# Exponentials of the transposed attention scores on the scalar engine: grouping of the per-head activations, with their semaphore waits and increments

A Trainium2 kernel in raw Bass, reviewed for correctness before it was run.

## The reference

~~~python
import numpy as np
import jax
import jax.numpy as jnp
def _softmax(x, axis=-1):
    return jax.nn.softmax(x, axis=axis)
def _gelu(x):
    return jax.nn.gelu(x, approximate=True)
def _silu(x):
    return jax.nn.silu(x)
def _sigmoid(x):
    return jax.nn.sigmoid(x)
def _layernorm(x, axis=-1, eps=1e-05):
    m = jnp.mean(x, axis=axis, keepdims=True)
    v = jnp.var(x, axis=axis, keepdims=True)
    return (x - m) / jnp.sqrt(v + eps)
def _scatter_add(tgt, idx, src, axis=0):
    return tgt.at[idx].add(src)
def _segment_sum(src, seg, n):
    return jax.ops.segment_sum(src, seg, n)
kernel_name = 'mk_recurrent_d2_jaxref_r4_1934f0'
def setup_inputs(seed: int=0):
    np.random.seed(seed)
    _w = jnp.asarray
    def _L0_attn_setup():
        import jax, jax.numpy as jnp
        import numpy as np
        B, T, D_IN, D_OUT, NH = (4, 512, 256, 256, 16)
        HD = D_OUT // NH
        SCALE = 1.0 / float(np.sqrt(HD))
        key = jax.random.key(seed)
        k1, k2, k3 = jax.random.split(key, 3)
        x = jax.random.normal(k1, (B, T, D_IN), dtype=jnp.float32)
        w_qkv = jax.random.normal(k2, (3 * D_OUT, D_IN), dtype=jnp.float32) / np.sqrt(D_IN)
        w_out = jax.random.normal(k3, (D_OUT, D_OUT), dtype=jnp.float32) / np.sqrt(D_OUT)
        return {'x': x, 'w_qkv': w_qkv, 'w_out': w_out}
    _L0_attn_in = _L0_attn_setup()
    def _L0_ffn_setup():
        import jax, jax.numpy as jnp
        import numpy as np
        DIM = 256
        HIDDEN = 768
        SCALE = 1.0 / 127.0
        def _dequant(w_int, dtype):
            return w_int.astype(dtype) * jnp.asarray(SCALE, dtype)
        key = jax.random.key(seed)
        k_x, k_g, k_u, k_d = jax.random.split(key, 4)
        x = jax.random.normal(k_x, (4, 512, DIM), dtype=jnp.float32)
        w_gate = jax.random.randint(k_g, (HIDDEN, DIM), -127, 128, dtype=jnp.int32)
        w_up = jax.random.randint(k_u, (HIDDEN, DIM), -127, 128, dtype=jnp.int32)
        w_down = jax.random.randint(k_d, (DIM, HIDDEN), -127, 128, dtype=jnp.int32)
        return {'x': x, 'w_gate': w_gate, 'w_up': w_up, 'w_down': w_down}
    _L0_ffn_in = _L0_ffn_setup()
    def _L1_attn_setup():
        import jax, jax.numpy as jnp
        import numpy as np
        from jax import lax
        D_MODEL = 256
        SEQ_LEN = 2048
        ORDER = 2
        BATCH = 2
        def _hyena_fwd(x, in_proj_w, in_proj_b, short_w, short_b, fw1, fb1, fw2, fb2, fw3, fb3, out_w, out_b):
            B, L, C = x.shape
            proj = (x @ in_proj_w + in_proj_b).reshape(B, L, C, ORDER + 1)
            v = proj[..., 0]
            x_branches = [proj[..., i] for i in range(1, ORDER + 1)]
            vc = v.transpose(0, 2, 1)
            vc = lax.conv_general_dilated(vc, short_w, window_strides=(1,), padding=((1, 1),), feature_group_count=C, dimension_numbers=('NCH', 'OIH', 'NCH'))
            v = (vc + short_b[None, :, None]).transpose(0, 2, 1)
            pos = jnp.linspace(0.0, 1.0, L, dtype=x.dtype)[:, None]
            h = jax.nn.gelu(pos @ fw1 + fb1, approximate=False)
            h = jax.nn.gelu(h @ fw2 + fb2, approximate=False)
            coefs = (h @ fw3 + fb3).reshape(L, C, ORDER)
            n = 2 * L
            v_fft = jnp.fft.rfft(v, n=n, axis=1)
            output = v
            for i in range(ORDER):
                h_fft = jnp.fft.rfft(coefs[:, :, i], n=n, axis=0)
                conv = jnp.fft.irfft(v_fft * h_fft[None], n=n, axis=1)[:, :L, :]
                output = x_branches[i] * conv
            return output @ out_w + out_b
        key = jax.random.key(seed)
        ks = jax.random.split(key, 16)
        s = 0.02
        return {'x': jax.random.normal(ks[0], (BATCH, SEQ_LEN, D_MODEL), jnp.float32), 'in_proj_w': jax.random.normal(ks[1], (D_MODEL, D_MODEL * (ORDER + 1)), jnp.float32) * s, 'in_proj_b': jax.random.normal(ks[2], (D_MODEL * (ORDER + 1),), jnp.float32) * s, 'short_w': jax.random.normal(ks[3], (D_MODEL, 1, 3), jnp.float32) * 0.5, 'short_b': jax.random.normal(ks[4], (D_MODEL,), jnp.float32) * s, 'fw1': jax.random.normal(ks[5], (1, 64), jnp.float32) * 0.5, 'fb1': jax.random.normal(ks[6], (64,), jnp.float32) * s, 'fw2': jax.random.normal(ks[7], (64, 128), jnp.float32) * 0.1, 'fb2': jax.random.normal(ks[8], (128,), jnp.float32) * s, 'fw3': jax.random.normal(ks[9], (128, D_MODEL * ORDER), jnp.float32) * 0.05, 'fb3': jax.random.normal(ks[10], (D_MODEL * ORDER,), jnp.float32) * s, 'out_w': jax.random.normal(ks[11], (D_MODEL, D_MODEL), jnp.float32) * s, 'out_b': jax.random.normal(ks[12], (D_MODEL,), jnp.float32) * s}
    _L1_attn_in = _L1_attn_setup()
    def _L1_ffn_setup():
        import jax, jax.numpy as jnp
        import numpy as np
        B, S, D, DO = (4, 512, 256, 256)
        E, K = (20, 2)
        key = jax.random.key(seed)
        ks = jax.random.split(key, 6)
        sc_d = 1.0 / np.sqrt(D)
        sc_h = 1.0 / np.sqrt(D // 4)
        return {'x': jax.random.normal(ks[0], (B, S, D), jnp.float32), 'wg1': jax.random.normal(ks[1], (D, D // 4), jnp.float32) * sc_d, 'bg1': jnp.zeros((D // 4,), jnp.float32), 'wg2': jax.random.normal(ks[2], (D // 4, 2 * E), jnp.float32) * sc_h, 'bg2': jnp.zeros((2 * E,), jnp.float32), 'We': jax.random.normal(ks[3], (E, D, DO), jnp.float32) * sc_d, 'be': jnp.zeros((E, DO), jnp.float32)}
    _L1_ffn_in = _L1_ffn_setup()
    _d = {'L0_attn_x': _L0_attn_in['x'], 'L0_attn_w_qkv': _L0_attn_in['w_qkv'], 'L0_attn_w_out': _L0_attn_in['w_out'], 'L0_ffn_w_gate': _L0_ffn_in['w_gate'], 'L0_ffn_w_up': _L0_ffn_in['w_up'], 'L0_ffn_w_down': _L0_ffn_in['w_down'], 'L1_attn_in_proj_w': _L1_attn_in['in_proj_w'], 'L1_attn_in_proj_b': _L1_attn_in['in_proj_b'], 'L1_attn_short_w': _L1_attn_in['short_w'], 'L1_attn_short_b': _L1_attn_in['short_b'], 'L1_attn_fw1': _L1_attn_in['fw1'], 'L1_attn_fb1': _L1_attn_in['fb1'], 'L1_attn_fw2': _L1_attn_in['fw2'], 'L1_attn_fb2': _L1_attn_in['fb2'], 'L1_attn_fw3': _L1_attn_in['fw3'], 'L1_attn_fb3': _L1_attn_in['fb3'], 'L1_attn_out_w': _L1_attn_in['out_w'], 'L1_attn_out_b': _L1_attn_in['out_b'], 'L1_ffn_wg1': _L1_ffn_in['wg1'], 'L1_ffn_bg1': _L1_ffn_in['bg1'], 'L1_ffn_wg2': _L1_ffn_in['wg2'], 'L1_ffn_bg2': _L1_ffn_in['bg2'], 'L1_ffn_We': _L1_ffn_in['We'], 'L1_ffn_be': _L1_ffn_in['be']}
    _x0 = _d['L0_attn_x']
    _d['L0_attn_x'] = jax.random.normal(jax.random.fold_in(jax.random.key(seed), 1), (8, 512, 256), dtype=_x0.dtype)
    del _x0
    return _d
def reference(L0_attn_x, L0_attn_w_qkv, L0_attn_w_out, L0_ffn_w_gate, L0_ffn_w_up, L0_ffn_w_down, L1_attn_in_proj_w, L1_attn_in_proj_b, L1_attn_short_w, L1_attn_short_b, L1_attn_fw1, L1_attn_fb1, L1_attn_fw2, L1_attn_fb2, L1_attn_fw3, L1_attn_fb3, L1_attn_out_w, L1_attn_out_b, L1_ffn_wg1, L1_ffn_bg1, L1_ffn_wg2, L1_ffn_bg2, L1_ffn_We, L1_ffn_be):
    def _L0_attn_ref(x, w_qkv, w_out):
        import jax, jax.numpy as jnp
        import numpy as np
        B, T, D_IN, D_OUT, NH = (4, 512, 256, 256, 16)
        HD = D_OUT // NH
        SCALE = 1.0 / float(np.sqrt(HD))
        b, t, _ = x.shape
        qkv = jnp.einsum('btd,ed->bte', x, w_qkv)
        qkv = qkv.reshape(b, t, 3, NH, HD)
        q, k, v = jnp.moveaxis(qkv, 2, 0)
        scores = jnp.einsum('bqhd,bkhd->bhqk', q, k) * SCALE
        causal_bias = (1.0 - jnp.tril(jnp.ones((t, t), dtype=x.dtype))) * -10000.0
        scores = scores + causal_bias
        attn = jax.nn.softmax(scores, axis=-1)
        out = jnp.einsum('bhqk,bkhd->bqhd', attn, v)
        out = out.reshape(b, t, D_OUT)
        return jnp.einsum('btd,ed->bte', out, w_out)
    def _L0_ffn_ref(x, w_gate, w_up, w_down):
        import jax, jax.numpy as jnp
        import numpy as np
        DIM = 256
        HIDDEN = 768
        SCALE = 1.0 / 127.0
        def _dequant(w_int, dtype):
            return w_int.astype(dtype) * jnp.asarray(SCALE, dtype)
        wg = _dequant(w_gate, x.dtype)
        wu = _dequant(w_up, x.dtype)
        wd = _dequant(w_down, x.dtype)
        gate = jnp.einsum('bsd,hd->bsh', x, wg)
        up = jnp.einsum('bsd,hd->bsh', x, wu)
        h = jax.nn.silu(gate) * up
        return jnp.einsum('bsh,dh->bsd', h, wd)
    def _L1_attn_ref(x, in_proj_w, in_proj_b, short_w, short_b, fw1, fb1, fw2, fb2, fw3, fb3, out_w, out_b):
        import jax, jax.numpy as jnp
        import numpy as np
        from jax import lax
        D_MODEL = 256
        SEQ_LEN = 2048
        ORDER = 2
        BATCH = 2
        def _hyena_fwd(x, in_proj_w, in_proj_b, short_w, short_b, fw1, fb1, fw2, fb2, fw3, fb3, out_w, out_b):
            B, L, C = x.shape
            proj = (x @ in_proj_w + in_proj_b).reshape(B, L, C, ORDER + 1)
            v = proj[..., 0]
            x_branches = [proj[..., i] for i in range(1, ORDER + 1)]
            vc = v.transpose(0, 2, 1)
            vc = lax.conv_general_dilated(vc, short_w, window_strides=(1,), padding=((1, 1),), feature_group_count=C, dimension_numbers=('NCH', 'OIH', 'NCH'))
            v = (vc + short_b[None, :, None]).transpose(0, 2, 1)
            pos = jnp.linspace(0.0, 1.0, L, dtype=x.dtype)[:, None]
            h = jax.nn.gelu(pos @ fw1 + fb1, approximate=False)
            h = jax.nn.gelu(h @ fw2 + fb2, approximate=False)
            coefs = (h @ fw3 + fb3).reshape(L, C, ORDER)
            n = 2 * L
            v_fft = jnp.fft.rfft(v, n=n, axis=1)
            output = v
            for i in range(ORDER):
                h_fft = jnp.fft.rfft(coefs[:, :, i], n=n, axis=0)
                conv = jnp.fft.irfft(v_fft * h_fft[None], n=n, axis=1)[:, :L, :]
                output = x_branches[i] * conv
            return output @ out_w + out_b
        return _hyena_fwd(x, in_proj_w, in_proj_b, short_w, short_b, fw1, fb1, fw2, fb2, fw3, fb3, out_w, out_b)
    def _L1_ffn_ref(x, wg1, bg1, wg2, bg2, We, be):
        import jax, jax.numpy as jnp
        import numpy as np
        B, S, D, DO = (4, 512, 256, 256)
        E, K = (20, 2)
        Bv, Sv, Dv = x.shape
        xf = x.reshape(-1, Dv)
        h = jax.nn.gelu(xf @ wg1 + bg1, approximate=False)
        logits = (xf @ 0.0 + (h @ wg2 + bg2))[:, :E] if False else (h @ wg2 + bg2)[:, :E]
        probs = jax.nn.softmax(logits, axis=-1)
        top_vals, top_idx = jax.lax.top_k(probs, K)
        N = xf.shape[0]
        gates = jnp.zeros((N, E), xf.dtype).at[jnp.arange(N)[:, None], top_idx].set(top_vals)
        def body(y, eb):
            We_e, be_e, g_e = eb
            return (y + g_e[:, None] * (xf @ We_e + be_e), None)
        y0 = jnp.zeros((N, be.shape[-1]), xf.dtype)
        y, _ = jax.lax.scan(body, y0, (We, be, gates.T))
        return y.reshape(Bv, Sv, -1)
    x = L0_attn_x
    xn = _layernorm(x, axis=-1)
    s = _L0_attn_ref(xn, L0_attn_w_qkv, L0_attn_w_out)
    g = _silu(_L0_ffn_ref(xn, L0_ffn_w_gate, L0_ffn_w_up, L0_ffn_w_down))
    x = x + s * g
    xn = _layernorm(x, axis=-1)
    s = _L1_attn_ref(xn, L1_attn_in_proj_w, L1_attn_in_proj_b, L1_attn_short_w, L1_attn_short_b, L1_attn_fw1, L1_attn_fb1, L1_attn_fw2, L1_attn_fb2, L1_attn_fw3, L1_attn_fb3, L1_attn_out_w, L1_attn_out_b)
    g = _silu(_L1_ffn_ref(xn, L1_ffn_wg1, L1_ffn_bg1, L1_ffn_wg2, L1_ffn_bg2, L1_ffn_We, L1_ffn_be))
    x = x + s * g
    return x
_drawn_inputs = setup_inputs
def setup_inputs(seed=0):
    import zlib
    import numpy as np
    out = dict(_drawn_inputs(seed))
    spreads = {'L1_ffn_bg1': (0.0, 0.1), 'L1_ffn_bg2': (0.0, 0.1), 'L1_ffn_be': (0.0, 0.1)}
    factors = {}
    for name, (base, spread) in spreads.items():
        noise = np.random.default_rng([zlib.crc32(name.encode()), seed]).standard_normal(out[name].shape)
        drawn = base * np.exp(spread * noise) if base else spread * noise
        out[name] = jnp.asarray(drawn.astype(out[name].dtype))
    for name, factor in factors.items():
        out[name] = (out[name] * factor).astype(out[name].dtype)
    return out
~~~

## The kernel before

This version passed the check below.

Parts that the change does not touch are left out, as marked.

~~~python
import math
import numpy as np
import concourse.bass as bass
from concourse import mybir
from contextlib import ExitStack
F32 = mybir.dt.float32
F32R = mybir.dt.float32r
F16 = mybir.dt.float16
I32 = mybir.dt.int32
U32 = mybir.dt.uint32
ALU = mybir.AluOpType
ACT = mybir.ActivationFunctionType
AX = mybir.AxisListType
P = 128
B, T, C = 8, 512, 256
NT = T // P
CC = C // P
NH, HD = 16, 16
NG, GH = 4, 4
SCALE = 1.0 / math.sqrt(HD)
FF = 768
NF = FF // P
QSCALE = 1.0 / 127.0
EPS = 1e-5
MASK = -10000.0 / SCALE
KS = 96
HG = 64
NE, TOPK = 20, 2
NBLK = B * T * TOPK // P + NE
CAP = B * T
NROWS = NE * CAP
FQ = 512
NQ = FQ // P
HI, LO = 0, 1
EARLY = 3
FIRST_HALF = 3
ZW = 448
M0 = 64
PAIRS = ((HI, HI), (HI, LO), (LO, HI))
Q_PARTS, K_PARTS = zip(*PAIRS)
# ... lines 41 to 44 left out
def program(nc, x, wqkvT, woutT, wguT, wdT, wg1, bg1, wg2, bg2, winT, bin_, short, wo2, bo2, fw1, fb1, fw2, fb2,
            fw3, fb3, We, be, ident_c, ramp_c, pos_c, dft_c, idft_c, out):
    x1_rows = nc.dram_tensor("x1_rows", (B, T, C), F32, kind="Internal").ap()
    xn2T_parts = nc.dram_tensor("xn2T_parts", (B, P, 2, CC, T), F32, kind="Internal").ap()
    qk_parts = nc.dram_tensor("qk_parts", (2, 2, P, 2, T), F32, kind="Internal").ap()
    slots_in = nc.dram_tensor("slots_in", (NROWS, C), F32, kind="Internal").ap()
    slots_out = nc.dram_tensor("slots_out", (NBLK * P, C), F32, kind="Internal").ap()
    ctx = ExitStack()
    with ctx:
        sem = lambda name: ctx.enter_context(nc.semaphore(name))
# ... lines 55 to 111 left out
        V = keep("V", [P, NT, NH, 2 * HD])
        G = keep("G", [P, NT, C])
# ... lines 114 to 150 left out
        wes_at = cursor[0]
        (PT,), e1 = share(("PT", [P, 2, GH, 1280], F32))
        (sil, h32, h), e2 = share(("sil", [P, 2, T], F32), ("h32", [P, 2, T], F32), ("h", [P, NF, 2, T], F32R))
        assert 4 * T * (4 + 2 * FIRST_HALF) <= 4 * GH * 1280
# ... lines 155 to 167 left out
        HN = at("HN", [P, 2, 2, C], Wqkv_at)
# ... lines 169 to 181 left out
        HA = at("HA", [P, 2, 2, C], Wgu_at + size(Fwd.shape, F32))
        HB = at("HB", [P, 2, 2, C], Wd_at)
# ... lines 184 to 206 left out
        Z = at("Z", [P, 2, NQ, C], st_at)
# ... lines 208 to 210 left out
        AHEAD, RING, HALF = 12, 6, 3
# ... lines 212 to 234 left out
        EACH = 4
        e_in = [sem(f"e_in{n}") for n in range(NE // EACH)]
        E_IN = 16 * (CC + 1)
        PS = ctx.enter_context(nc.psum_tensor("PS", [P, 8, T], F32))
# ... lines 239 to 248 left out
        U = {n: sem("u_" + n) for n in """xT_in win_in inv_in wo_in edges vx_ps vx_sb conv0 conv tr v2_hi v2_lo vf_ps vf_sb
# ... lines 250 to 253 left out
        PLAN_STEPS = 25
        SPECTRUM_BANK = {(0, 0): 0, (0, 1): 4, (1, 0): 6, (1, 1): 7}
# ... lines 256 to 269 left out
        ND = 20
# ... lines 271 to 280 left out
        X_BANK = (4, 5, 0, 1)
# ... lines 282 to 341 left out
        def first_tap(act, b):
            for m in range(CC):
                act.wait_ge(U["vx_sb"], 4 * b + m + 1)
                if m == 0:
                    at_least(act, U["tr"], b)
                    act.wait_ge(U["edges"], 2 if b > 0 else 1)
                act.activation(cv[:, 0, m, :], vt[:, m, 0:T], ACT.Identity, scale=shortc[:, m, 0:1],
                               bias=shortc[:, m, 3:4]).then_inc(U["conv0"], 1)
        def split_v_high(act, b):
# ... lines 351 to 434 left out
        FILTER_PARTS = 7
        EARLY_PIECES = 8
# ... lines 437 to 483 left out
        REST = 16 * 6
        names = """x_in ln_var ln_std ln_done tx xnT_hi xnT_lo qk_ps qk_hi qk_lo v_ps v_sb
            gu_ps silu_sb h32_sb h_hi h_lo h_lo_last down_ps g_sb ln2_var ln2_std ln2_done cnt counted counts_in ranked sent t2 xn2T_hi xn2T_lo hg_ps hg_sb
            lg_ps lg_in lge_sb x1_out xn2T_out xres_in unit maxed m_parts mt mrow_sb m_in st_ps
            exped masked pv ot_sb otr rinv_sb on_sb ont ont_0 ont_1 op y_sb x1_sb step spare_clear x1_half"""
        S = {n: sem("s_" + n) for n in names.split()}
        UNITS = ((3, (0, 1), 512), (3, (2, 3), 512), (2, (0, 1), 384), (2, (2, 3), 384),
                 (1, (0, 1, 2, 3), 256), (0, (0, 1, 2, 3), 128))
        NU = len(UNITS)
        BANK = (2, 0, 4, 6, 4, 6)
        PIECES = (((0, 0, 0),), ((1, 0, 512), (3, 384, 896)), ((2, 0, 1024),))
        WIDTH = (512, 512, 256)
        COL = {0: 0, 1: 512, 2: 1024, 3: 896}
# ... lines 497 to 512 left out
        STACKED = 16 * 7
        def up_to(b):
            return min(b, B) if isinstance(b, int) else b
        ROUTE_STEPS = 16
# ... lines 517 to 540 left out
        COUNT_BANK = (1, 3)
# ... lines 542 to 545 left out
        def attention_sync(sp):
# ... lines 547 to 556 left out
            def stack(b, g):
                if g == 0:
                    sp.wait_ge(S["spilt"][0], 32 * (b + 1))
                at_least(sp, S["st_ps"], 48 * (b - 1) + 12 * (g + 1))
                if g == 2:
                    sp.wait_ge(S["spilt"][1], 32 * (b + 1))
                sp.dma_start(f(qs[M0:M0 + 2, GH * g:GH * g + GH, :]),
                             nothing[0:2, :].unsqueeze(1).to_broadcast([2, GH * T // C, C])
                             ).then_inc(S["stack_in"][g], 16)
                for n, (dst, parts) in enumerate(((qs, Q_PARTS), (ks, K_PARTS))):
                    for blk, part in enumerate(parts):
                        sp.dma_start(
                            f(dst[HD * blk:HD * blk + HD, GH * g:GH * g + GH, :]),
# ... lines 570 to 594 left out
            def load_convolution():
                sp.wait_ge(S["st_ps"], 48 * B)
                sp.dma_start(st_win[:, :, :], winT.rearrange("(c p) n -> p c n", p=P)).then_inc(U["win_in"], 16)
                sp.dma_start(f(xT[:, :, :, :]), xn2T_parts[0]).then_inc(U["xT_in"], 16)
# ... lines 599 to 679 left out
        def attention_tensor(pe):
# ... lines 681 to 725 left out
            def project_v(b, tiles):
                for t in tiles:
                    if t == 0:
                        at_least(pe, S["exped"], 48 * b)
                    if t == 2:
                        at_least(pe, S["ot_sb"], NG * b)
# ... lines 732 to 736 left out
            def gate_up(b, tiles, halves=range(2)):
                for i in tiles:
# ... lines 739 to 750 left out
                    elif i == 2:
                        at_least(pe, S["exped"], 48 * b)
                    elif i == 3:
                        pe.wait_ge(S["v_sb"], 2 * (b + 1))
# ... lines 755 to 793 left out
            def route_hidden(b, mlps, c):
                if c == 0:
                    pe.wait_ge(S["xn2T_lo"], b + 1)
                    pe.wait_ge(S["h32_sb"], NF * mlps)
                for n, (i, j) in enumerate(PAIRS):
                    last = pe.matmul(PS[:, 7, :], Wg1[:, i, c, :], xn2T[:, j, c, :], start=c == 0 and n == 0,
                                     stop=c == CC - 1 and n == 2, skip_group_check=True)
# ... lines 801 to 836 left out
            def unit(b, g, u):
# ... lines 838 to 858 left out
                a_bank = 1 if keys > 256 else T // keys
                for n, (j, out) in enumerate(zip(heads, places)):
                    hd = GH * g + j
                    pe.matmul(out, qs[:, hd, P * qt:P * qt + P], ks[:, hd, 0:keys], start=n % a_bank == 0,
                              stop=False, skip_group_check=True)
                for n in range(len(heads) // a_bank):
# ... lines 865 to 874 left out
            def transposed_scores(b, g, j):
                hd = GH * g + j
                if hd == 0:
                    pe.wait_ge(S["xnT_lo"], up_to(b + 2))
                    pe.wait_ge(S["h32_sb"], NF * (b + 1))
                if j == 0:
                    pe.wait_ge(S["m_in"], 16 * (NG * b + g + 1))
                for n, piece in enumerate(PIECES):
                    if hd > 0:
                        pe.wait_ge(S["exped"], 48 * b + 3 * (hd - 1) + n + 1)
                    for kt, col, _ in piece:
                        last = pe.matmul(PS[:, 4 + n, col:col + T - P * kt], ks[:, hd, P * kt:P * kt + P],
                                         qs[:, hd, P * kt:T], start=True, stop=True)
                    last.then_inc(S["st_ps"], 1)
            def values(b, g, tiles):
                if 0 in tiles:
                    at_least(pe, S["ot_sb"], NG * b + g)
                    if g == 0:
                        at_least(pe, S["lg_in"], b)
                    pe.wait_ge(S["exped"], 48 * b + 12 * (g + 1))
                    pe.wait_ge(S["masked"], 16 * b + 4 * (g + 1))
                for kt in tiles:
                    for j in range(GH):
                        last = pe.matmul(PS[32 * j:32 * j + 32, 7, P * kt:T], V[:, kt, GH * g + j, :],
                                         PT[:, g % 2, j, COL[kt]:COL[kt] + T - P * kt],
                                         start=kt == 0, stop=kt == NT - 1, skip_group_check=True)
                if NT - 1 in tiles:
                    last.then_inc(S["pv"], 1)
            SPECTRUM = {(NG, 1): (0, 0)}
            GATES = {(NG - 1, NU): ((0,), (0,)), (NG, 1): ((0,), (1,)), (NG, 2): ((1,), (0,)),
                     (NG, NU): ((1,), (1,))}
            COUNT_AT = (4, 5)
            TURNED_AT = (1, 3, 4, 5)
            VALUES_AT = {1: (0, 1), 5: (2,)}
# ... lines 909 to 920 left out
                            project_v(b + 1, (1,))
                        if s == 1 and u == 1 and not first:
                            route_logits(b - 1)
                        if s == NG and u == COUNT_AT[last] and not first:
                            counts(b - 1, COUNT_BANK[last])
                        if s == NG and u == NU and not first:
                            pe.wait_ge(S["counts_in"], b)
                        if (s, u) in GATES and not last:
                            gate_up(b + 1, *GATES[s, u])
                        if last and (s, u) in SPECTRUM:
                            filter_spectrum(*SPECTRUM[s, u])
                        if s <= NG and u in TURNED_AT:
                            transposed_scores(b, s - 1, TURNED_AT.index(u))
                        if 2 <= s <= NG and u == NU - 1:
                            values(b, s - 2, (3,))
                    if s < NG:
                        maxima_as_rows(b, s)
            def heads_as_rows(b, last):
                for qt in range(NT):
                    if qt == 0:
                        pe.wait_ge(S["ot_sb"], NG * (b + 1))
                        pe.wait_ge(S["mrow_sb"], NG * (b + 1))
                        if not last:
                            pe.wait_ge(S["h32_sb"], NF * (b + 1) + 2)
                        else:
                            pe.wait_ge(h_first, 2)
                    for g in range(NG):
                        last = pe.transpose(PS[:, qt, P * g:P * g + P], OT[:, g, P * qt:P * qt + P], ident[:, :])
                    last.then_inc(S["otr"], 1)
            def output_transposes(b):
                pe.wait_ge(S["on_sb"], NT * (b + 1))
                for c in range(CC):
                    for t in range(NT):
                        last = pe.transpose(PS[:, c, P * t:P * t + P], On[:, t, P * c:P * c + P], ident[:, :])
                last.then_inc(S["ont"], 1)
            def project_out(b):
                pe.wait_ge(S["ont_0"], b + 1)
                pe.wait_ge(S["ont_1"], b + 1)
                for t in range(NT):
                    for c in range(CC):
                        last = pe.matmul(PS[:, 2 + t // 2, C * (t % 2):C * (t % 2) + C],
                                         OnT[:, c, P * t:P * t + P], Wout[:, c, :],
                                         start=c == 0, stop=c == CC - 1)
                    if t % 2:
                        last.then_inc(S["op"], 1)
            def sequence(b, first=False, last=False):
                gate_up(b, range(EARLY, NF))
                if not last:
                    transposed_x(b + 1)
                if first:
                    pe.wait_ge(d_sb, 1)
                down(b, first)
                if first:
                    pe.wait_ge(w_ms, 3)
                    pe.wait_ge(id16, 1)
                unit(b, 0, 0)
                if last:
                    filter_step(0)
                unit(b, 0, 1)
                for u in range(2, NU):
                    if not last and u < NU - 1:
                        project_qk(b + 1, (u - 2,))
                    if last and u == 4:
                        filter_step(1)
                    unit(b, 0, u)
                if not last:
                    project_qk(b + 1, (3,))
                else:
                    filter_step(2)
                if not first:
                    route_hidden(b - 1, b + 1, 0)
                maxima_as_rows(b, 0)
                if not first:
                    route_hidden(b - 1, b + 1, 1)
                attention(b, first, last)
                heads_as_rows(b, last)
                if not last:
                    project_v(b + 1, (2, 3))
                else:
                    filter_spectrum(0, 1)
                output_transposes(b)
                if not last:
                    gate_up(b + 1, (2,))
                if first:
                    pe.wait_ge(rest_in, REST)
                    pe.wait_ge(g1_lo, 1)
                project_out(b)
                if last:
                    filter_spectrum(1, 0)
                    filter_spectrum(1, 1)
            def idle_pair(tile, columns, halves=True):
                for n, rows in enumerate((slice(0, 64), slice(64, P)) if halves else (slice(0, P),)):
                    pe.matmul(PS[:, n, 0:columns], tile[rows, 0:P], tile[rows, 0:columns], start=True, stop=True)
            def clock_up():
                pe.wait_ge(i_zero, 2)
                for n in range(8):
                    idle_pair(idle32, T, halves=False)
                for n in range(4):
                    idle_pair(idle32, T)
                for n in range(4):
                    idle_pair(idle16, T)
                for n in range(3):
                    idle_pair(idle32, T)
                    idle_pair(idle16, P, halves=False)
                    idle_pair(idle16, P, halves=False)
            clock_up()
            pe.wait_ge(ident_in, 16)
            transposed_x(0)
            for m in range(4):
                project_qk_first(m)
            pe.wait_ge(gu_sb, 1)
            gate_up(0, (0, 1))
            project_v(0, range(NT))
            gate_up(0, (2,))
            sequence(0, first=True)
            with pe.Fori(1, B - 1) as b:
                sequence(b)
            sequence(B - 1, last=True)
            pe.wait_ge(t_lo, 2)
            pe.wait_ge(h_sb, 1)
            project(pe, 0, (0, 1))
            route_transposes(B - 1)
            project(pe, 0, (2,))
            for c in range(CC):
                route_hidden(B - 1, B, c)
            route_logits(B - 1)
            project(pe, 0, (3,))
            transposes(pe, 0)
            counts(B - 1, 3)
            pe.wait_ge(S["counts_in"], B)
            forward(pe, 0)
            pe.wait_ge(r_pool, 1)
            pe.wait_ge(r_dve, PLAN_STEPS)
            for n in range(2):
                last = pe.matmul(PS[:, 4, 128 * n:128 * n + NBLK], ones[:, :], spread[:, n, :], start=True, stop=True)
            last.then_inc(r_ps, 1)
        def attention_scalar(act):
            def split_x(b):
                act.wait_ge(S["tx"], b + 1)
                at_least(act, S["gu_ps"], 2 * NF * b)
                act.activation(xnT[:, HI, :, :], PS[:, 4:6, :], ACT.Copy).then_inc(S["xnT_hi"], 1)
            def split_qk(b):
                for m in range(4):
                    if m == 0:
                        at_least(act, S["on_sb"], NT * (b - 1))
                        at_least(act, S["ont"], b - 1)
                    act.wait_ge(S["qk_ps"], 4 * b + m + 1)
                    dst = khl if m % 2 else qhl
                    act.activation(dst[:, m // 2, HI, :], PS[:, m % 2, :], ACT.Copy).then_inc(S["qk_hi"], 1)
            def keep_v(b):
                for n in range(2):
                    act.wait_ge(S["v_ps"], 2 * b + n + 1)
                    if n == 0:
                        at_least(act, S["pv"], NG * b)
                    act.activation(V[:, 2 * n:2 * n + 2, :, 0:HD].rearrange("p t h d -> p (t h) d"),
                                   PS[:, 6 + n, :].rearrange("p (x d) -> p x d", d=HD), ACT.Copy
                                   ).then_inc(S["v_sb"], 1)
            def silu_of_gate(b, i):
                act.wait_ge(S["gu_ps"], 2 * NF * b + 2 * i + 1)
                if i == 0:
                    at_least(act, S["pv"], NG * b - 1)
                if i == FIRST_HALF:
                    at_least(act, S["pv"], NG * b)
                if i >= 2:
                    act.wait_ge(S["h32_sb"], NF * b + i - 1)
                act.activation(sil[:, i % 2, :], PS[:, BANK[i], :], ACT.Silu, scale=QSCALE
                               ).then_inc(S["silu_sb"], 1)
            def hidden(b, i):
                act.wait_ge(S["h32_sb"], NF * b + i + 1)
                if i == 0:
                    at_least(act, S["down_ps"], 2 * b)
                act.activation(h[:, i, HI, :], h32[:, i % 2, :], ACT.Copy).then_inc(S["h_hi"], 1)
            def gate_of_output(b, first, last):
                if not last:
                    split_x(b + 1)
                for n in range(2):
                    if n == 1 and not first:
                        split_x1(b - 1)
                    act.wait_ge(S["down_ps"], 2 * b + n + 1)
                    if n == 0:
                        at_least(act, S["y_sb"], 2 * b)
                    act.activation(G[:, 2 * n:2 * n + 2, :].rearrange("p t e -> p (t e)"), PS[:, n, :],
                                   ACT.Silu, scale=QSCALE).then_inc(S["g_sb"], 1)
            def split_x1(b):
                act.wait_ge(S["t2"], b + 1)
                act.wait_ge(S["op"], 2 * (b + 1))
                act.activation(xn2T[:, HI, :, :], PS[:, 2:4, :], ACT.Copy).then_inc(S["xn2T_hi"], 1)
            def route_hidden(b):
                act.wait_ge(S["hg_ps"], b + 1)
                act.activation(hgT[:, :], PS[:, 7, :], ACT.Gelu, bias=bg1c[:, 0:1]).then_inc(S["hg_sb"], 1)
            def route_exps(b):
                act.wait_ge(S["lg_in"], b + 1)
                act.activation(lge[:, :, :], lg[:, :, :], ACT.Exp).then_inc(S["lge_sb"], 1)
            def exps(b, g, j):
                if j == 0 and g >= 2:
                    act.wait_ge(S["pv"], NG * b + g - 1)
                if g == 0 and j == 0:
                    at_least(act, S["pv"], NG * b)
                    act.wait_ge(S["down_ps"], 2 * (b + 1))
                hd = GH * g + j
                for n, width in enumerate(WIDTH):
                    act.wait_ge(S["st_ps"], 48 * b + 3 * hd + n + 1)
                    act.activation(PT[:, g % 2, j, 512 * n:512 * n + width], PS[:, 4 + n, 0:width], ACT.Exp,
                                   scale=SCALE).then_inc(S["exped"], 1)
            def keep_heads(b, g):
                act.wait_ge(S["pv"], NG * b + g + 1)
                if g == 0:
                    for half in S["spilt"]:
                        act.wait_ge(half, 32 * up_to(b + 2))
                act.activation(OT[:, g, :], PS[:, 7, :], ACT.Copy).then_inc(S["ot_sb"], 1)
            def attention(b, first, last):
                for s in range(1, NG + 2):
                    if s >= 3:
                        keep_heads(b, s - 3)
                    if s == 3 and not first:
                        route_exps(b - 1)
                    if s == NG + 1 and not last:
                        silu_of_gate(b + 1, 0)
                        silu_of_gate(b + 1, 1)
                    if s <= NG:
                        for j in range(GH):
                            exps(b, s - 1, j)
                    if s == NG + 1:
                        keep_heads(b, NG - 1)
            def filter_hidden():
                act.wait_ge(f_ps, 1)
                act.activation(h1s[:, :], PS[0:64, 0, :], ACT.Gelu, bias=fb1c[:, 0:1]).then_inc(f_sb, 1)
                act.wait_ge(f_ps, 2)
                act.activation(h2s[:, :], PS[:, 1, :], ACT.Gelu, bias=fb2c[:, 0:1]).then_inc(f_sb, 1)
            def filter_high():
                act.wait_ge(f_cf, 1)
                act.activation(v2[:, HI, :, :], Zf[:, :, :], ACT.Copy).then_inc(f_hi, 1)
            def spectrum_imaginary(half):
                act.wait_ge(f_ps, 5 + 2 * half)
                act.activation(HB[:, half, :, :].rearrange("p a c -> p (a c)"), PS[:, SPECTRUM_BANK[half, 1], :],
                               ACT.Copy).then_inc(h_sb, 1)
            def spectrum_real(half):
                act.wait_ge(f_ps, 4 + 2 * half)
                for dst in (HA, HN):
                    act.activation(dst[:, half, :, :].rearrange("p a c -> p (a c)"),
                                   PS[:, SPECTRUM_BANK[half, 0], :], ACT.Copy).then_inc(h_sb, 1)
            def split_output(b):
                act.wait_ge(S["ont"], b + 1)
                at_least(act, S["xn2T_out"], 16 * b)
                at_least(act, S["hg_ps"], b)
                act.activation(OnT[:, 0, :], PS[:, 0, :], ACT.Copy).then_inc(S["ont_0"], 1)
            def sequence(b, first=False, last=False):
                for i in range(EARLY, NF):
                    silu_of_gate(b, i)
                    hidden(b, i)
                gate_of_output(b, first, last)
                if last:
                    act.wait_ge(m_in, 16 * 8)
                    act.activation(Fwd[:, HI, :, :], st_f[:, :, :], ACT.Copy).then_inc(t_hi, 1)
                if last:
                    filter_hidden()
                if not last:
                    split_qk(b + 1)
                if not first:
                    route_hidden(b - 1)
                if last:
                    filter_high()
                attention(b, first, last)
                if not last:
                    hidden(b + 1, 0)
                    hidden(b + 1, 1)
                    keep_v(b + 1)
                if last:
                    act.wait_ge(U["win_in"], 16 * 3)
                    act.activation(Win[:, HI, :, :], st_win[:, :, :], ACT.Copy).then_inc(t_hi, 1)
                    spectrum_imaginary(0)
                split_output(b)
                if not last:
                    silu_of_gate(b + 1, 2)
                    hidden(b + 1, 2)
            act.wait_ge(q_zero, 1)
            for g in (2, 3):
                act.activation(qs[:, GH * g:GH * g + GH, :].rearrange("p h t -> p (h t)"),
                               nothing[0:KS, 0:1].to_broadcast([KS, GH * T]), ACT.Copy).then_inc(q_cleared, 1)
            act.wait_ge(qkv_in, 16)
            act.activation(Wqkv[:, HI, :, :], st_qkv[:, :, :], ACT.Copy).then_inc(qkv_hi, 1)
            split_x(0)
            split_qk(0)
            for i in range(EARLY):
                if i == 0:
                    act.wait_ge(gu_sb, 1)
                    act.wait_ge(qkv_lo, 1)
                if i == 2:
                    act.wait_ge(v_ones, 1)
                    keep_v(0)
                    act.wait_ge(d_in, 16)
                    act.activation(Wd[:, :, :], st_d[:, :, :], ACT.Copy).then_inc(d_sb, 1)
                    act.wait_ge(d_sb, 1)
                silu_of_gate(0, i)
                hidden(0, i)
            act.wait_ge(g1_in, 16)
            act.activation(Wg1[:, HI, :, :], st_g1[:, :, :], ACT.Copy).then_inc(g1_hi, 1)
            act.wait_ge(ident_in, 16)
            act.activation(ident16[:, :], ident[:, :], ACT.Copy).then_inc(id16, 1)
            act.wait_ge(g1_lo, 1)
            act.wait_ge(rest_in, REST)
            sequence(0, first=True)
            with act.Fori(1, B - 1) as b:
                sequence(b)
            sequence(B - 1, last=True)
            spectrum_real(1)
            spectrum_imaginary(1)
            projected(act, 0, (0, 1))
            first_tap(act, 0)
            act.activation(idle_a[:, :], neghalf[:, 0:1], ACT.Gelu)
            split_x1(B - 1)
            projected(act, 0, (2,))
            route_hidden(B - 1)
            route_exps(B - 1)
            projected(act, 0, (3,))
            split_v_high(act, 0)
            transformed(act, 0)
        def attention_vector(dve):
            NORM_X = (xin, stats, mv, veps, rstd, xn, "ln_var", "ln_std", "ln_done")
            NORM_X1 = (xres, stats2, mv2, veps2, rstd2, xn2, "ln2_var", "ln2_std", "ln2_done")
            def norm_stats(b, norm):
                src, st, _, _, _, _, var_sem, _, _ = norm
                if norm is NORM_X:
                    dve.wait_ge(S["x_in"], 16 * (b + 1))
                else:
                    dve.wait_ge(S["x1_sb"], b + 1)
                for t in range(NT):
                    last = dve.bn_stats(st[:, t, :], src[:, t, :])
                last.then_inc(S[var_sem], 1)
            def norm_variance(b, norm):
                _, st, m_, ve, _, _, var_sem, _, _ = norm
                dve.wait_ge(S[var_sem], 3 * b + 1)
                dve.memset(idle_v[:, 0:1], 0.0)
                for t in range(NT):
                    last = dve.bn_aggr(m_[:, t, :], st[:, t, :])
                last.then_inc(S[var_sem], 1)
                dve.wait_ge(S[var_sem], 3 * b + 2)
                dve.tensor_scalar(ve[:, :], m_[:, :, 1], EPS, None, ALU.add).then_inc(S[var_sem], 1)
            def norm_rows(b, norm):
                src, _, m_, _, rs, dst, _, std_sem, done_sem = norm
                if norm is NORM_X:
                    at_least(dve, S["tx"], b)
                dve.wait_ge(S[std_sem], b + 1)
                for t in range(NT):
                    dve.tensor_scalar(dst[:, t, :], src[:, t, :], m_[:, t, 0:1], rs[:, t:t + 1],
                                      ALU.subtract, ALU.mult).then_inc(S[done_sem], 1)
            def norm(b, which):
                norm_stats(b, which)
                norm_variance(b, which)
                norm_rows(b, which)
            def split_x(b):
                dve.wait_ge(S["xnT_hi"], b + 1)
                dve.tensor_tensor(xnT[:, LO, :, :], PS[:, 4:6, :], f(xnT[:, HI, :, :]), ALU.subtract
                                  ).then_inc(S["xnT_lo"], 1)
            def split_qk(b, tiles):
                for m in tiles:
                    dve.wait_ge(S["qk_hi"], 4 * b + m + 1)
                    dst = khl if m % 2 else qhl
                    dve.tensor_tensor(dst[:, m // 2, LO, :], PS[:, m % 2, :], f(dst[:, m // 2, HI, :]),
                                      ALU.subtract).then_inc(S["qk_lo"], 1)
            def gated(b, i):
                dve.wait_ge(S["gu_ps"], 2 * NF * b + 2 * i + 2)
                dve.wait_ge(S["silu_sb"], NF * b + i + 1)
                if i >= 2:
                    dve.wait_ge(S["h_hi"], NF * b + i - 1)
                    dve.wait_ge(S["h_lo"], (NF - 1) * b + i - 1)
                dve.scalar_tensor_tensor(out=h32[:, i % 2, :], in0=PS[:, BANK[i] + 1, :], scalar=QSCALE,
                                         in1=sil[:, i % 2, :], op0=ALU.mult, op1=ALU.mult
                                         ).then_inc(S["h32_sb"], 1)
            def last_hidden_low(b):
                dve.wait_ge(S["h_hi"], NF * (b + 1))
                dve.tensor_tensor(h[:, NF - 1, LO, :], h32[:, (NF - 1) % 2, :], f(h[:, NF - 1, HI, :]), ALU.subtract
                                  ).then_inc(S["h_lo_last"], 1)
            def route_logits(b):
                dve.wait_ge(S["lg_ps"], b + 1)
                logits = PS[:, 7, 0:P].rearrange("p (t e) -> p t e", t=NT)[:, :, 0:NE]
                route_step(dve, b, 1, dve.tensor_tensor(
                    lg[:, :, :], logits, bg2b[:, :].unsqueeze(1).to_broadcast([P, NT, NE]), ALU.add))
                route_step(dve, b, 2, dve.tensor_reduce(out=small[:, 0, :], in_=lg[:, :, :], op=ALU.max, axis=AX.X))
                dve.tensor_tensor(lg[:, :, :], lg[:, :, :],
                                  small[:, 0, :].unsqueeze(2).to_broadcast([P, NT, NE]),
                                  ALU.subtract).then_inc(S["lg_in"], 1)
            def route_choice(b, part):
                if part == 0:
                    dve.wait_ge(S["lge_sb"], b + 1)
                    route_step(dve, b, 3, dve.tensor_reduce(out=small[:, 1, :], in_=lge[:, :, :], op=ALU.add, axis=AX.X))
                    route_step(dve, b, 4, dve.reciprocal(small[:, 2, :], small[:, 1, :]))
                    route_step(dve, b, 5, dve.tensor_tensor(lg[:, :, :], lge[:, :, :],
                                                       small[:, 2, :].unsqueeze(2).to_broadcast([P, NT, NE]), ALU.mult))
                if part == 1:
                    dve.memset(idle_v[:, 0:1], 0.0)
                    for t in range(NT):
                        last = dve.max(out=top8[:, t, :], in_=lg[:, t, :])
                    route_step(dve, b, 6, last)
                if part == 2:
                    dve.memset(idle_v[:, 0:1], 0.0)
                    for t in range(NT):
                        last = dve.max_index(out=idx8[:, t, :], in_max=top8[:, t, :], in_values=lg[:, t, :])
                    route_step(dve, b, 7, last)
                    route_step(dve, b, 8, dve.tensor_copy(gates[:, bass.ds(NT * b, NT), :], top8[:, :, 0:TOPK]), wait=False)
                    route_step(dve, b, 9, dve.tensor_copy(chf[:, :, :], idx8[:, :, 0:TOPK]))
                    dve.tensor_copy(chosen[:, bass.ds(b, 1), :, :].rearrange("p o t k -> p (o t) k"), chf[:, :, :])
                if part == 3:
                    for k in range(TOPK):
# ... lines 1325 to 1573 left out
        def attention_gpsimd(pool):
# ... lines 1575 to 1581 left out
            def masks(b, ahead):
                for g in range(NG):
                    if g == NG - 1 and ahead:
                        power(b + 2, veps, rstd, "ln_var", "ln_std")
                    for j in range(GH):
                        pool.wait_ge(S["exped"], 48 * b + 3 * (GH * g + j + 1))
                        pool.tensor_tensor(idle_p[:, GH * g + j:GH * g + j + 1], neghalf[:, 0:1],
                                           neghalf[:, 0:1], ALU.mult)
                        p = PT[:, g % 2, j, :]
                        first = p[:, 0:1024].rearrange("p (a k) -> p a k", a=2)[:, :, 0:P]
                        second = p[:, 896:896 + 2 * P].rearrange("p (a k) -> p a k", a=2)
# ... lines 1593 to 1666 left out
        NI = NBLK // RING
        POS_PARTS = 8
# ... lines 1669 to 1703 left out
        W = {n: sem("e_" + n + "_of") for n in "xT out kept".split()}
# ... lines 1705 to 1824 left out
        X = {n: sem("x_" + n) for n in "idle prem acc_sb sg_sb prod out_sb".split()}
# ... lines 1826 to 1832 left out
        def first_choice(act, n):
            act.wait_ge(X["got"][n % 2], 128 * (n // 2 + 1))
            at_least(act, X["out_sb"], n - 1)
            for t in range(NT):
                last = act.activation(acc[:, n % 2, t, :], yg[:, n % 2, 0, t, :], ACT.Identity, scale=gate(n, t, 0))
            last.then_inc(X["prem"], 1)
        def silu_of_mixture(act, n):
# ... lines 1840 to 1995 left out
def kernel(**inputs):
# ... lines 1997 to 2022 left out
    args = {name: nc.dram_tensor(name, v.shape, mybir.dt.from_np(v.dtype), kind="ExternalInput").ap()
            for name, v in arrays.items()}
    args["out"] = nc.dram_tensor("out", (B, T, C), F32, kind="ExternalOutput").ap()
# ... lines 2026 to 2028 left out
~~~

## The change

Each head's transposed scores fill banks 4 and 5 of PSUM and half of bank 6, and the scalar engine used to exponentiate them with three activations. The new version handles the two full banks in one activation of 1024 columns, then the 256 columns of bank 6 in a second one. This saves one fixed instruction cost per head. The first activation waits for two score pieces and adds two to `exped`, so each head still contributes three and the other engines keep their counts.

~~~diff
--- before.py
+++ after.py
@@ -1117,12 +1117,14 @@
                 if g == 0 and j == 0:
                     at_least(act, S["pv"], NG * b)
                     act.wait_ge(S["down_ps"], 2 * (b + 1))
                 hd = GH * g + j
-                for n, width in enumerate(WIDTH):
-                    act.wait_ge(S["st_ps"], 48 * b + 3 * hd + n + 1)
-                    act.activation(PT[:, g % 2, j, 512 * n:512 * n + width], PS[:, 4 + n, 0:width], ACT.Exp,
-                                   scale=SCALE).then_inc(S["exped"], 1)
+                act.wait_ge(S["st_ps"], 48 * b + 3 * hd + 2)
+                act.activation(PT[:, g % 2, j, 0:1024].rearrange("p (a k) -> p a k", a=2), PS[:, 4:6, :], ACT.Exp,
+                               scale=SCALE).then_inc(S["exped"], 2)
+                act.wait_ge(S["st_ps"], 48 * b + 3 * hd + 3)
+                act.activation(PT[:, g % 2, j, 1024:1280], PS[:, 6, 0:256], ACT.Exp,
+                               scale=SCALE).then_inc(S["exped"], 1)
             def keep_heads(b, g):
                 act.wait_ge(S["pv"], NG * b + g + 1)
                 if g == 0:
                     for half in S["spilt"]:
~~~

## The check

The check is the build for the chip, then a run in the instruction-level simulator with its race detector on. The run must end, and the outputs must be finite and agree with the reference within bounds. The ways it can end:

A. it passes
B. a data race: two accesses to the same memory (SBUF, PSUM or DRAM) that nothing orders, a PSUM bank conflict among them
C. a semaphore race: a wait that different increments can meet, or an increment or clear that is not ordered with a wait and can change what the wait sees
D. deadlock or hang: instructions wait on each other for ever, whether the build finds the cycle, the simulator stops, or the run times out
E. NaN or inf turns up in an output or on the way
F. wrong values: finite, but they differ from the reference by more than the check allows
G. a read of memory that was never written or still holds another tile's data, or an access out of bounds
H. the build refuses the kernel: no space, an operand or instruction that the hardware rules do not allow, or a check of the builder such as low-precision accumulation
I. the chip stops the program with an error

## The review, before the run

**Shapes and layout.** `PS[:, 4:6, :]` is [128, 2, 512]. `PT[:, g % 2, j, 0:1024].rearrange("p (a k) -> p a k", a=2)` is also [128, 2, 512], with a = 0 on columns 0–511 and a = 1 on 512–1023. These are the old destinations for n = 0 and n = 1. The tail, 1024:1280 from `PS[:, 6, 0:256]`, is the old n = 2. One activation reading two banks already exists in `split_x`, which also uses `PS[:, 4:6, :]`.

**Written before read.** Bank 4 receives kt = 0, 512 columns. Bank 5 receives kt = 1 at columns 0–383 and kt = 3 at 384–511, so it is full. Bank 6 receives kt = 2, 256 columns. All 1024 columns that the merged activation reads are fresh.

**`st_ps`, PE to ACT.** PE adds one per piece in order, three per head. The merged activation waits for `48 * b + 3 * hd + 2`, which means pieces 0 and 1 of this head are complete. The tail waits for `+ 3`. Dropping the `+ 1` wait loses nothing. The loop-register form of the value is the same as before.

**`exped`, ACT to PE.** For head hd, PE waits for `48 * b + 3 * (hd - 1) + n + 1` before rewriting bank 4 + n.
- n = 0 needs +1. The counter jumps from +0 to +2 when the merged read completes, so bank 4 is free by then.
- n = 1 needs +2. The same increment meets it, and that activation has also finished bank 5.
- n = 2 needs +3, which the tail supplies after reading bank 6.

No wait is met before its bank has been read. ACT is the only producer in the code shown and increments in order, so no two unordered increments can meet one wait.

**Other readers of `exped`.** `values` waits for `48 * b + 12 * (g + 1)`, `masks` for `48 * b + 3 * (GH * g + j + 1)`, and `project_v` and `gate_up` for `48 * b`. All are multiples of three, reached only by the tail's increment. The total is 16 × 3 = 48 per batch, or 384 after eight, as before.

**Deadlock.** ACT now holds bank 4 until piece 1 exists. In `transposed_scores`, pieces 0, 1 and 2 are issued in one call. Piece 1 of head hd waits only for +2 of head hd − 1, and ACT produces that from pieces 0 and 1 of hd − 1. The dependency always points to an earlier head, and hd = 0 has no `exped` wait. There is no cycle.

**PSUM banks.** While ACT reads banks 4 and 5, PE may write piece 2 in bank 6, which is a different bank. Values accumulate in bank 7. Later users of banks 4 and 5, such as `gate_up` tile 2 and the next `transposed_x`, come behind the full 48 count.

**PT reuse.** The first activation now writes 1024 columns at once, but the `pv` and `down_ps` waits stand at the head of `exps`, ahead of any write. The overlay with `sil`, `h32` and `h` is protected as before. `masks` touches a head only after its third count, while ACT is on another head's columns.

**Numerics.** The function, scale, inputs and dtypes are unchanged.

**Least trusted place.** `.then_inc(S["exped"], 2)` is a compute increment other than one. The Trainium skill's overview (its Key Constraints) gives compute increments as one, and no other compute instruction in the visible code adds two. If the builder accepts only one here, the build refuses the kernel. The call takes an explicit amount and DMAs pass 16 through it, so an add of two is probably encodable. A detector that expects every waited value to appear exactly might also object to +1 being skipped, but a greater-or-equal wait with one ordered producer gives it little ground.

Chances: A 0.82, B 0.03, C 0.03, D 0.02, E 0.01, F 0.01, G 0.01, H 0.06, I 0.01.

Forecast: A

## The result

The version passed the check. It also gave the right result on a Trainium2 chip.

## Why

The change regroups work on ScalarE, so the question is whether the counters still mean what the other engines take them to mean.

**The merged read against its writers.** PE adds one to `st_ps` per piece, in order, and the merged activation waits for `48 * b + 3 * hd + 2`. At that value pieces 0 and 1 of this head have completed. Piece 0 fills bank 4. Piece 1, `((1, 0, 512), (3, 384, 896))`, fills bank 5 with 384 columns and then 128. So all of `PS[:, 4:6, :]` is fresh. With the old first wait, `+ 1`, the read of bank 5 would have been unordered with piece 1.

**The next head's write against this read.** `transposed_scores` waits for `48 * b + 3 * (hd - 1) + n + 1` before bank 4 + n is rewritten. For hd = 1 and b = 0 the waits are 1, 2 and 3. ScalarE now takes the counter from 0 to 2, then to 3.
- The waits for 1 and 2 are both met when the merged activation completes. It has then read banks 4 and 5.
- The wait for 3 is met only by the tail, which reads bank 6.

The skipped value 1 is harmless because the wait is `wait_ge` and one in-order engine raises the counter in the code shown.

**The totals.** Each head still adds 2 + 1 = 3, so a batch adds 48. `values` waits at `48 * b + 12 * (g + 1)` and `masks` at `48 * b + 3 * (GH * g + j + 1)`. Both are multiples of three, reached only after the tail. Had the merged activation kept `.then_inc(S["exped"], 1)`, a batch would have added 32. For b = 0, PE's second piece of the third head would then wait for 5 while the first two heads had given only 4. ScalarE's merged activation for the third head would wait for that same piece, and both would stop.

**Cycles.** In PE's order, piece 1 of a head follows piece 0 directly and asks only for the previous head's exponentials. In ScalarE's order, the previous head's two activations come before this head's merged one. Each of these waits therefore points back to earlier work. A wait by piece 1 on this head's own exponentials would have closed a cycle, because ScalarE now touches bank 4 only after piece 1.

**Layout.** The destination view splits columns 0 to 1023 into two runs of 512. Run a goes to column 512·a, as `512 * n` did. `COL`, with kt = 3 at 896, is unchanged, so `masks` and `values` find the same data.

**Reuse of PT.** The waits on `pv` and `down_ps` still stand ahead of both activations, so the wider first write begins no earlier than the old first write was allowed to.

**The builder.** An increment of two on a compute instruction was the open point, and the build and the simulator accepted it here. That does not show that every amount or every engine is accepted. No run isolates any of these orderings, so the slips described above are not run. Users of `exped` or of banks 4 to 6 in the left-out lines are covered only by the pass as a whole. No timing is given, so the saving is not shown.

## On a chip

The check counts a PSUM bank conflict as a race, but a simulator pass is not a run of the real engines. An overlap of two engines on one PSUM bank and 32-partition quadrant is something the Trainium skill's PSUM page says the hardware reports as an error, mostly with wrong data for colliding reads, instead of stalling. Here the chip run gave the right result, which agrees with the ordering read from the code, though one reported result does not cover every timing.

## The review in hindsight

The forecast was right. The deciding step was taking each `exped` wait in turn under the new sequence +2, +3: "The same increment meets it, and that activation has also finished bank 5." Together with the unchanged 48 per batch, that accounts for the visible waits on `exped`.

The deadlock step was also sound. It saw that ScalarE now holds bank 4 until piece 1 exists, then checked that piece 1 depends only on the previous head.

The place named as least trusted, the increment of two, was a fair doubt, since no other visible compute instruction adds more than one. The pass shows it was legal here. The review rightly treated the overview's figure of one as a possible builder rule without letting it decide the forecast.

## What to carry to other kernels

When two instructions that each signal are merged into one, list every wait on that semaphore and check two things: the merged increment keeps the total, and no wait is met before the reads or writes it stands for are complete. Raise the merged instruction's own wait to cover all of its inputs. Then check that none of those inputs needs, directly or through other waits, a signal that this same merged instruction gives.
